# A change to a kernel

A Trainium2 kernel in raw Bass. Each change is traced through the code before it is run; then its result is given, and at the end why.

## The inputs

From the reference program:

~~~python
kernel_name = 'mk_metaformer_d4_conv_nchw128_r2_08458f'
~~~

The reference program's inputs, by name, type and shape:

~~~text
x: float32 [4, 64, 128, 128]
L0_conv_qkv_w: float32 [192, 64]
L0_conv_proj_w: float32 [64, 64]
L0_conv_proj_b: float32 [64]
L0_conv_bias_table: float32 [225, 4]
L0_ffn_gate_w: float32 [32, 64]
L0_ffn_gate_b: float32 [32]
L0_ffn_weight1: float32 [32, 65, 256]
L0_ffn_weight2: float32 [32, 257, 64]
L1_conv_gamma: float32 [64]
L1_conv_beta: float32 [64]
L1_conv_w_lbp: float32 [64, 64, 3, 3]
L1_conv_w_1x1: float32 [64, 64, 1, 1]
L1_conv_b_1x1: float32 [64]
L1_ffn_router_w: float32 [64, 8]
L1_ffn_router_b: float32 [8]
L1_ffn_expert_w: float32 [8, 64, 64]
L1_ffn_expert_b: float32 [8, 64]
L2_conv_kernel_td: float32 [64, 1, 9, 64]
L2_conv_kernel_dt: float32 [64, 1, 9, 64]
L2_conv_kernel_lr: float32 [64, 1, 9, 64]
L2_conv_kernel_rl: float32 [64, 1, 9, 64]
L2_ffn_gate_w: float32 [32, 64]
L2_ffn_gate_b: float32 [32]
L2_ffn_weight1: float32 [32, 65, 256]
L2_ffn_weight2: float32 [32, 257, 64]
L3_conv_w_d: float32 [4, 64, 1, 1, 1]
L3_conv_w_u: float32 [4, 64, 1, 3, 3]
L3_conv_w_r: float32 [4, 64, 1, 3, 3]
L3_conv_w_l: float32 [4, 64, 1, 3, 3]
L3_conv_bn_d: float32 [4, 4, 64]
L3_conv_bn_u: float32 [4, 4, 64]
L3_conv_bn_r: float32 [4, 4, 64]
L3_conv_bn_l: float32 [4, 4, 64]
L3_ffn_router_w: float32 [64, 8]
L3_ffn_router_b: float32 [8]
L3_ffn_expert_w: float32 [8, 64, 64]
L3_ffn_expert_b: float32 [8, 64]
~~~

## The kernel

This version passes the check below. Parts that the changes do not touch are left out, as marked.

~~~python
import numpy as np
import concourse.bass as bass
from concourse import mybir
from contextlib import ExitStack
FP32 = mybir.dt.float32
ALU = mybir.AluOpType
ACT = mybir.ActivationFunctionType
AX = mybir.AxisListType
B, C, H, W = 4, 64, 128, 128
S = H * W
class Link:
    def __init__(self, eng, sem):
        self.eng, self.sem, self.base, self.n = eng, sem, 0, 0
# ... lines 14 to 36 left out
    def sb(self, name, shape, dt=FP32):
        return self.ctx.enter_context(self.nc.sbuf_tensor(f"{self.stage}_{name}", shape, dt))
    def ps(self, name, shape, dt=FP32):
        return self.ctx.enter_context(self.nc.psum_tensor(f"{self.stage}_{name}", shape, dt))
    def sem(self, name):
        self.sems.append(self.nc.alloc_semaphore(name=f"{self.stage}_{name}"))
        return self.sems[-1]
def eye(pool, link, m):
    link(pool.memset(m, 0.0))
    link(pool.affine_select(out=m, in_=m, compare_op=ALU.not_equal, fill=1.0, base=0,
                            pattern=[[-1, 128]], channel_multiplier=1))
# ... lines 48 to 69 left out
def stage_window_attention(nc, x, qkv_w, proj_w, proj_b, bias_table, tok):
    WS, NH, SHIFT = 8, 4, 4
# ... lines 72 to 75 left out
    NX = 4
    SCALE = float(C // NH) ** -0.5
    EPS = 1e-6
    with ExitStack() as ctx:
# ... lines 80 to 96 left out
        cut = a.sb("cut", [128, 3, 64])
        xs = a.sb("xs", [128, NX, 8, 128])
# ... lines 99 to 121 left out
        const_ready = a.sem("const_ready")
# ... lines 123 to 125 left out
        x_in = [a.sem(f"x_in{i}") for i in range(NX)]
# ... lines 127 to 183 left out
        def _(sp):
            sp.wait_ge(zeros_ready, 1)
            for g in range(2):
# ... lines 187 to 191 left out
                for qr in range(WS):
                    src = bass.AP(bias_table.tensor, qr * 15 * NH, [[NH, 8], [15 * NH, 8], [1, 8 * NH]])
                    sp.dma_start(table[64 * g + 8 * qr:64 * g + 8 * qr + 8, :, :].rearrange(
                        "p (i j) h -> p i (j h)", i=8), src).then_inc(const_in, 16)
            def halves(i):
                return [(WS * i + SHIFT + 4 * half) % H if isinstance(i, int) else WS * i + SHIFT + 4 * half
                        for half in range(2)]
            def load(bp, i, n, k):
                sp.wait_ge(x1_ready, n + 1)
                for half, r in enumerate(halves(i)):
                    src = x[bass.ds(2 * bp, 2), :, bass.ds(r, 4), :].rearrange("g c h w -> (g c) h w")
                    sp.dma_start(xs[:, k, 4 * half:4 * half + 4, :], src).then_inc(x_in[k], 16)
# ... lines 204 to 225 left out
        def _(pool):
# ... lines 227 to 239 left out
            def normalise(u, j):
                pool.wait_ge(sum_ready, u + 1)
                p = sc[:, j % 2, :, :, :]
                r = sm[:, j % 2, 1, :, :].unsqueeze(3).to_broadcast([128, STEP, NH, 64])
                pool.tensor_tensor(p, p, r, ALU.mult).then_inc(probs_ready, 1)
# ... lines 245 to 353 left out
        def _(act):
# ... lines 355 to 391 left out
            def root(m):
                act.wait_ge(log_ready, 2 * m + 2)
                act.activation(sq[:, :, :], sq[:, :, :], ACT.Exp, scale=-0.5).then_inc(rstd_ready, 1)
            def save_turned(q, par, half):
                act.wait_ge(x1_turned, 2 * q + half + 2)
                act.wait_ge(stored[par], 32 * (q - par) + 16)
                act.activation(xt[:, par, 4 * half:4 * half + 4, :].rearrange("p r c -> p (r c)"), pL[:, :],
                               ACT.Copy).then_inc(xt_saved, 1)
# ... lines 400 to 442 left out
        def _(pe):
            pe.wait_ge(const_ready, 1)
# ... lines 445 to 493 left out
            def mean(m, half, k):
                pe.wait_ge(x_in[k], 8 * (m - k) + 32)
# ... lines 496 to 558 left out
def stage_choice_ffn(nc, stage, tok, gate_w, gate_b, weight1, weight2):
    E, K, HID = 32, 8, 256
    TS = 8
    TILE = 128 * TS
    NT = S // TILE
    EPS = 1e-5
    XR = 4
    with ExitStack() as ctx:
# ... lines 567 to 581 left out
        logits = a.sb("logits", [128, S])
        bs = a.sb("bs", [128, B * TS, 6])
        apart = a.sb("apart", [128, B * TS])
        rest = a.sb("rest", [128, B * TS])
# ... lines 586 to 591 stand in the diff
        firstf = a.sb("firstf", [128, 1])
        idf = a.sb("idf", [128, K])
        rows_at = a.sb("rows_at", [128, K], U32)
        ex = a.sb("ex", [128, K])
        zsum = a.sb("zsum", [128, 2])
        spent = a.sb("spent", [128, S // 2])
        xs = spent[:, :].rearrange("p (t b j c) -> p t b j c", t=XR, b=B, j=TS)
        val = a.sb("val", [128, K])
        rows = a.sb("rows", [128, K, C])
        rn = a.sb("rn", [128, K, C])
        rq = a.sb("rq", [128, K, C])
        rs = a.sb("rs", [128, 2, K])
# ... lines 604 to 630 left out
        const_ready = a.sem("const_ready")
        tables_ready = a.sem("tables_ready")
        gate_in = a.sem("gate_in")
        w_in = a.sem("w_in")
# ... lines 635 to 637 left out
        x_in = [a.sem(f"x_in{i}") for i in range(XR)]
# ... lines 639 to 645 left out
        logits_saved = a.sem("logits_saved")
# ... lines 647 to 669 left out
        def _(sp):
            def load(t):
                for b in range(B):
                    if t >= XR:
                        sp.wait_ge(h_turned, B * (t - XR) + b + 1)
                    sp.dma_start(xs[:, t % XR, b, :, :].rearrange("p j c -> p (j c)"),
                                 tok[b * S + t * TILE:b * S + (t + 1) * TILE, :].rearrange(
                                     "(p j) c -> p (j c)", j=TS)).then_inc(x_in[t % XR], 16)
# ... lines 678 to 684 left out
            for p in range(2):
                sp.dma_start(w1[64 * p:64 * p + 64, :, :],
                             weight1[p:E:2, 0:C, :].rearrange("q d h -> d q h")).then_inc(w_in, 16)
            sp.dma_start(b1[:, :], weight1[:, C, :]).then_inc(w_in, 16)
            for m in range(2):
                sp.dma_start(w2[:, m, :, :], weight2[:, 128 * m:128 * m + 128, :].rearrange(
                    "e h o -> h e o")).then_inc(w_in, 16)
            for b in range(B):
                sp.dma_start(b2[E * b:E * b + E, :], weight2[:, HID, :]).then_inc(w_in, 16)
        @block.gpsimd
        def _(pool):
# ... lines 696 to 698 left out
            pool.iota(first[:, :], pattern=[[0, 1]], base=0, channel_multiplier=1).then_inc(const_ready, 1)
# ... lines 700 to 709 left out
            pool.iota(trash[:, :], pattern=[[1, K]], base=B * S, channel_multiplier=K).then_inc(tables_ready, 1)
# ... lines 711 to 718 left out
            pool.wait_ge(scattered, 16 * K)
        @block.vector
        def _(dve):
            link = Link(dve, dve_done)
            dve.wait_ge(const_ready, 1)
# ... lines 724 to 729 left out
            dve.tensor_tensor(gate_rows[:, :, :], gate_rows[:, :, :], gate_mean[:, :].unsqueeze(2).to_broadcast([E, 2, C]),
                              ALU.subtract).then_inc(gate_cut, 1)
            def stats(t):
                dve.wait_ge(x_in[t % XR], 16 * B * (t // XR + 1))
                for b in range(B):
                    for j in range(TS):
                        ins = dve.bn_stats(bs[:, TS * b + j, :], xs[:, t % XR, b, j, :])
                link(ins)
                var = st[:, t % XR, :, :].rearrange("p b j -> p (b j)")
                dve.tensor_tensor(rest[:, :], bs[:, :, 2], bs[:, :, 5], ALU.add)
                link(dve.tensor_tensor(apart[:, :], bs[:, :, 1], bs[:, :, 4], ALU.subtract))
                link(dve.scalar_tensor_tensor(var, apart[:, :], C / 4.0, apart[:, :], ALU.mult, ALU.mult))
                dve.tensor_tensor(var, var, rest[:, :], ALU.add).then_inc(var_ready, 1)
            def scale(t):
                v = st[:, t % XR, :, :].rearrange("p b j -> p (b j)")
# ... lines 745 to 747 left out
                for b in range(B - 1):
                    x = xs[:, t % XR, b, :, :]
                    dve.tensor_tensor(x, x, bcast(st[:, t % XR, b, :], TS), ALU.mult).then_inc(h_ready[b], 1)
            stats(0)
            dve.wait_ge(gate_turned, 1)
            dve.tensor_copy(gate_cols[:, :], pA[:, 0:E]).then_inc(gate_ready, 1)
            stats(1)
            for t in range(NT):
# ... lines 756 to 763 stand in the diff
            link(dve.tensor_scalar(idf[:, :], idf[:, :], firstf[:, 0:1], None, ALU.add))
            dve.tensor_copy(rows_at[:, :], idf[:, :]).then_inc(at_ready, 1)
            dve.wait_ge(tables_ready, 1)
            dve.tensor_tensor(dia[:, :, :], own[:, :].unsqueeze(1).to_broadcast([128, K, E]),
                              bcast(idf[:, :], K, E), ALU.mult).then_inc(dia_ready, 1)
# ... lines 769 to 773 left out
            ids = pB[:, 0:K * E].rearrange("p (k e) -> p k e", k=K)
            link(dve.tensor_scalar(weight[:, :, :], ids, idf[:, 0:1], val[:, 0:1], ALU.is_equal, ALU.mult))
            for k in range(1, K):
# ... lines 777 to 784 left out
            dve.wait_ge(rows_in, 16 * K)
# ... lines 786 to 823 left out
            dve.wait_ge(w_in, 16 * NW)
# ... lines 825 to 830 left out
        def _(act):
            act.wait_ge(const_ready, 1)
            act.wait_ge(gate_in, 16 * NGATE)
            def root(t):
                v = st[:, t % XR, :, :].rearrange("p b j -> p (b j)")
                act.wait_ge(var_ready, t + 1)
                act.activation(v, v, ACT.Sqrt, bias=eps[:, 0:1], scale=1.0 / C).then_inc(std_ready, 1)
# ... lines 838 to 843 left out
            def save(n):
# ... lines 845 to 847 left out
                act.activation(ht[:, n % 2, :], pH[n % 2][:, :], ACT.Copy).then_inc(ht_saved, 1)
            def save_logits(t):
                act.wait_ge(gates_ready, B * t + B)
                out = logits[:, t * TILE:(t + 1) * TILE].rearrange("q (p j m) -> q m j p", j=TS // 2, m=2)
                for m in range(2):
                    act.activation(out[:, m, :, :], pL[t % 2][m][:, :].rearrange("q (j p) -> q j p", p=128), ACT.Identity,
                                   bias=gb[:, 0:1]).then_inc(logits_saved, 1)
# ... lines 855 to 875 left out
            act.activation(hid_t[:, :, :].rearrange("p m r -> p (m r)"), pH[1][:, 0:256], ACT.Copy).then_inc(hid_saved, 1)
        @block.tensor
        def _(pe):
            pe.wait_ge(const_ready, 1)
# ... lines 880 to 882 left out
            def turn(n):
                t, b = n // B, n % B
                pe.wait_ge(h_ready[b], t + 1)
                if n >= 2:
                    pe.wait_ge(ht_saved, n - 1)
                for j in range(TS // 2):
                    ins = pe.transpose(pH[n % 2][:, 128 * j:128 * j + 128],
                                       xs[:, t % XR, b, 2 * j:2 * j + 2, :].rearrange("p j c -> p (j c)"), ident[:, :])
                ins.then_inc(h_turned, 1)
            def gates(n):
                t, b = n // B, n % B
                pe.wait_ge(ht_saved, n + 1)
                if b == 0 and t >= 2:
                    pe.wait_ge(logits_saved, 2 * (t - 2) + 2)
# ... lines 897 to 909 left out
            pe.wait_ge(w_in, 16 * NW)
# ... lines 911 to 934 left out
def stage_conv_bn(nc, tok, gamma, beta, w_lbp, w_1x1, b_1x1):
    TS = 8
    TILE = 128 * TS
    R, P2 = TILE // W, W // 2
    NT = S // TILE
    EPS_LN, EPS_BN = 1e-6, 1e-5
    POOL_SCALES = (1, 3)
    with ExitStack() as ctx:
        a = Arena(nc, ctx, "cb")
        ident = a.sb("ident", [128, 128])
        halves = a.sb("halves", [128, 128])
# ... lines 946 to 957 left out
        xs = a.sb("xs", [128, B, TS, C])
# ... lines 959 to 961 left out
        stats = a.sb("stats", [128, B * NT, 6])
# ... lines 963 to 975 left out
        const_ready = a.sem("const_ready")
        w_in = a.sem("w_in")
# ... lines 978 to 980 left out
        x_in = [a.sem(f"x_in{i}") for i in range(B)]
# ... lines 982 to 1008 left out
        def over_strips(eng, body, link=None, per=0):
# ... lines 1010 to 1026 left out
        def _(sp):
# ... lines 1028 to 1042 left out
            def load(n, par):
                sp.wait_ge(sum_ready, n + 1)
                sp.dma_start(xs[:, par, :, :].rearrange("p (q j) c -> p q (j c)", j=2),
                             tokens_by_pair(n)).then_inc(r_in[par], 16)
# ... lines 1047 to 1102 left out
        def _(dve):
# ... lines 1104 to 1156 left out
            dve.tensor_tensor(sh, gam[:, 1:2], sh, ALU.subtract).then_inc(bn_ready, 1)
            def add_relu(n):
# ... lines 1159 to 1167 left out
                else:
                    for half in range(2):
                        here, there = slice(64 * half, 64 * half + 64), slice(64 - 64 * half, 128 - 64 * half)
                        ins = dve.scalar_tensor_tensor(out[here, :], p[there, :], 0.0, before[here, :], ALU.max, ALU.add)
                ins.then_inc(y_ready, 1)
            def add_rest(n):
# ... lines 1174 to 1177 left out
                dve.tensor_tensor(h[:, par, :, :].rearrange("p t c -> p (t c)"),
                                  xs[:, par, :, :].rearrange("p t c -> p (t c)"), pY[par][:, :], ALU.add).then_inc(sum_ready, 1)
# ... lines 1180 to 1185 left out
        def _(act):
            act.wait_ge(const_ready, 1)
# ... lines 1188 to 1191 left out
            def root(t, b, n):
                s = st[:, b, 1, :]
                act.wait_ge(var_ready, n + 3)
                act.activation(s, s, ACT.Sqrt, bias=eps[:, 0:1], scale=1.0 / C).then_inc(std_ready, 1)
            def save(t, b, n):
                act.wait_ge(h_turned, n + 5)
                dst = u[:, b, bass.ds(t * R, R), :].rearrange("q r (a j) -> q j r a", j=TS // 2)
                act.activation(dst, pH[b % 2][:, :].rearrange("q (j r a) -> q j r a", j=TS // 2, r=R),
                               ACT.Copy).then_inc(u_saved, 1)
# ... lines 1201 to 1204 left out
            def normalise(n):
                b, i, k = n // NT, n % NT, n % 4
                top, bottom = i == 0, i == NT - 1
# ... lines 1208 to 1225 left out
        def _(pe):
            pe.wait_ge(const_ready, 1)
# ... lines 1228 to 1236 left out
            def turn(t, b, n):
                pe.wait_ge(h_ready[b], t + 1)
                pe.wait_ge(u_saved, n + 1)
                for j in range(TS // 2):
                    ins = pe.transpose(pH[b % 2][:, 128 * j:128 * j + 128],
                                       h[:, b, 2 * j:2 * j + 2, :].rearrange("p j c -> p (j c)"), ident[:, :])
                ins.then_inc(h_turned, 1)
            pipelined(pe, NT, [(turn, 0)])
            for k in range(2):
                pe.wait_ge(mean_in, k + 1)
                pe.matmul(pC[k][:, 0:1], halves[:, :], mv[:, k:k + 1], start=True, stop=True).then_inc(mean_out, 1)
# ... lines 1248 to 1285 left out
class Beat:
    def __init__(self, n, k, q):
        self.n, self.k, self.q = n, k, q
    def plus(self, d):
        return Beat(self.n + d, (self.k + d) % 6, self.q + (self.k + d) // 6)
    def within(self, count):
        return not isinstance(self.n, int) or self.n < count
def since(eng, sem, value):
    if not isinstance(value, int) or value > 0:
        eng.wait_ge(sem, value)
def stage_top2_ffn(nc, stage, tok, router_w, router_b, expert_w, expert_b, gate_rows, rows=None, image=None):
    E = 8
    TS = 8
    J = 2 * TS
    TILE = 128 * TS
    NB = B * S // (2 * TILE)
    EPS = 1e-5
# ... lines 1303 to 1308 stand in the diff
        eps = a.sb("eps", [128, 1])
        order = a.sb("order", [128, E])
# ... lines 1311 to 1317 stand in the diff
        nm = a.sb("nm", [128, 2, J])
        h = a.sb("h", [128, 2, TS, C, 2])
        ht = a.sb("ht", [128, HR, 2, TS * 128])
        lc = a.sb("lc", [128, 2, 256])
# ... lines 1322 to 1330 left out
        el = z[:, 0, 0, 0:4 * C].rearrange("p (q c) -> p q c", q=4)
        rl = z[:, 1, 0, 0:E]
        oc = a.sb("oc", [128, 2, 512])
        y = a.sb("y", [128, 2, 2, TS, C]) if rows is None else None
# ... lines 1335 to 1338 left out
        pool_done = a.sem("pool_done")
        dve_done = a.sem("dve_done")
        const_ready = a.sem("const_ready")
# ... lines 1342 to 1348 stand in the diff
        scale_ready = a.sem("scale_ready")
        h_ready = a.sem("h_ready")
        h_turned = a.sem("h_turned")
# ... lines 1352 to 1360 left out
        gs_saved = a.sem("gs_saved")
# ... lines 1362 to 1374 left out
        def tokens(m):
            return tok[m * 2 * TILE:(m + 1) * 2 * TILE, :].rearrange("(a p j) c -> p a (j c)", a=2, j=TS)
        def tokens_of_columns(t):
            b, w0 = t * TS // W, t * TS % W
            v = tok[b * S:(b + 1) * S, :].rearrange("(r s w) c -> s r w c", s=2, w=W)
            return v[:, :, w0:w0 + TS, :].rearrange("s r t c -> s r (t c)")
        def x_of(m, i):
            if rows is None:
                return xs[:, m.k, i, :, :]
            return rows.rearrange("p c b w -> p (b w) c")[:, bass.ds(m.n * J + TS * i, TS), :]
        def y_of(m, i):
            v = y[:, m.k % 2, i, :, :] if rows is None else x_of(m, i)
# ... lines 1387 to 1410 stand in the diff
                             gs[:, m % 2, :]).then_inc(g_out[m % 2], 16)
            def spread_gates(m, i):
                sp.wait_ge(g_out[m % 2], 16 * (m // 2 + 1))
                for q in range(4):
                    since(sp, mixed, 8 * (m - 1) + 4 * i + q + 1)
                    src = gate_rows[m, 2 * q:2 * q + 2, 1024 * i:1024 * i + 1024]
                    sp.dma_start(z[:, i, q, :], src.partition_broadcast(C)).then_inc(g_in[i][q], 16)
            def store(m):
                if rows is None:
                    sp.wait_ge(y_ready, 2 * m + 2)
                    sp.dma_start(tokens(m), y[:, m % 2, :, :, :].rearrange("p a j c -> p a (j c)")).then_inc(stored[m % 2], 16)
                elif (m + 1) * J % W == 0:
                    b = m * J // W
                    sp.wait_ge(y_ready, 2 * m + 2)
                    for cs in (slice(16 * i, 16 * i + 16) for i in range(4)):
                        dst = image[b:b + 1, cs, :, :].rearrange("a c (r s) w -> s r (a c) w", s=2)
                        for s in range(2):
# ... lines 1428 to 1440 stand in the diff
                spread_gates(0, i)
                if rows is not None:
                    load_columns(7 + i)
            for n in range(NB):
                if rows is None and XR <= n + 4 < NB:
                    load(n + 4)
                if rows is not None and 2 * n + 9 < 2 * NB:
                    load_columns(2 * n + 9)
# ... lines 1449 to 1458 left out
            if rows is None:
# ... lines 1460 to 1464 left out
        def _(pool):
            link = Link(pool, pool_done)
            pool.memset(eps[:, :], EPS)
            pool.memset(rw[:, :], 0.0)
            pool.memset(h[:, :, :, :, :], 1.0)
            eye(pool, link, ident[:, :])
            pool.iota(order_i[:, :], pattern=[[-1, E]], base=E, channel_multiplier=0).then_inc(const_ready, 1)
# ... lines 1472 to 1489 stand in the diff
                    dve.wait_ge(x_in[m.k], m.q * 16 + 16)
                else:
                    dve.wait_ge(joined, 2 * m.n + 2)
                for i in range(2):
                    x = x_of(m, i)
# ... lines 1495 to 1497 left out
                dve.tensor_tensor(apart, bs[:, :, 1], bs[:, :, 4], ALU.subtract)
# ... lines 1499 to 1502 left out
            def norm(m):
                since(dve, h_ready, 2 * m.n - 2)
                s, t = sd[:, m.k % 2, :], nm[:, m.k % 2, :]
                dve.wait_ge(std_ready, m.n + 1)
                link(dve.reciprocal(s, var))
                dve.scalar_tensor_tensor(t, total, -0.5, s, ALU.mult, ALU.mult).then_inc(scale_ready, 1)
# ... lines 1509 to 1515 left out
            def route(m):
                for i in range(2):
                    dve.wait_ge(logits_turned, 2 * m.n + i + 1)
                    v = pX[i][:, 256:512].rearrange("p (s q e) -> p q s e", s=2, q=4)[:, :, :, 0:E]
                    dve.tensor_copy(lg[:, TS * i:TS * i + TS, :].rearrange("p (q s) e -> p q s e", q=4), v).then_inc(lg_saved, 1)
                dve.wait_ge(lg_saved, 2 * m.n + 2)
                pick(0)
                flat = lg[:, :, :].rearrange("p t e -> p (t e)")
                link(dve.scalar_tensor_tensor(flat, one[:, 0, :, :].rearrange("p t e -> p (t e)"), -BIG, flat, ALU.mult, ALU.add))
                pick(1)
                dve.tensor_tensor(ex[:, :], mx[:, 1, :], mx[:, 0, :], ALU.subtract).then_inc(gap_ready, 1)
            def gate(m):
                dve.wait_ge(gap_exp, m.n + 1)
                link(dve.tensor_scalar(gt[:, 0, :], ex[:, :], 1.0, None, ALU.add))
                dve.reciprocal(gt[:, 0, :], gt[:, 0, :])
                link(dve.tensor_tensor(one[:, 1, :, :], one[:, 1, :, :], bcast(ex[:, :], J, E), ALU.mult))
                link(dve.tensor_tensor(one[:, 0, :, :], one[:, 0, :, :], one[:, 1, :, :], ALU.add))
                since(dve, gates_turned, m.n - 1)
                dve.tensor_tensor(gates[:, m.k % 2, :, :].rearrange("p e j -> p j e"), one[:, 0, :, :],
                                  bcast(gt[:, 0, :], J, E), ALU.mult).then_inc(gates_ready, 1)
# ... lines 1536 to 1540 left out
            def beat(n):
                weigh(n, 0, [0, 1])
                if n.plus(1).within(NB):
                    gate(n.plus(1))
                weigh(n, 0, [2, 3])
                if n.plus(3).within(NB):
                    stats(n.plus(3))
                weigh(n, 1, range(4))
                if n.plus(2).within(NB):
                    route(n.plus(2))
# ... lines 1551 to 1563 stand in the diff
        def _(act):
            act.wait_ge(const_ready, 1)
            def root(m):
                act.wait_ge(var_ready, m.n + 1)
                act.activation(mom[:, 2, :], mom[:, 2, :], ACT.Sqrt, bias=eps[:, 0:1], scale=1.0 / C).then_inc(std_ready, 1)
            def normalise(m, i):
                act.wait_ge(scale_ready, m.n + 1)
                since(act, h_turned, 4 * m.n + 2 * i - 2)
                x = x_of(m, i)
                for j in range(TS):
                    at = slice(TS * i + j, TS * i + j + 1)
                    ins = act.activation(h[:, i, j, 0:C - 1, :], bcast(x[:, j, 0:C - 1], C - 1, 2), ACT.Identity,
                                         bias=nm[:, m.k % 2, at], scale=sd[:, m.k % 2, at])
                ins.then_inc(h_ready, 1)
            def save_turned(m, i):
                since(act, z_ready, 8 * m.n - 24 + 4 * i + 4)
                for s in range(2):
                    act.wait_ge(h_turned, 4 * m.n + 2 * i + s + 1)
                    act.activation(ht[:, m.k % HR, i, 512 * s:512 * s + 512], pT[s][:, :], ACT.Copy).then_inc(ht_saved, 1)
            def save_logits(m, i):
                act.wait_ge(logits_ready, 2 * m.n + i + 1)
                since(act, logits_turned, 2 * m.n + i - 1)
                act.activation(lc[:, i, :], pX[i][:, 0:256], ACT.Copy).then_inc(lc_saved, 1)
            def save_gates(m):
                act.wait_ge(gates_turned, m.n + 1)
                since(act, g_out[m.k % 2], m.q * 48 + 16 * (m.k // 2))
                act.activation(gs[:, m.k % 2, :], pT[0][:, 0:128], ACT.Copy).then_inc(gs_saved, 1)
            def gap(m):
                act.wait_ge(gap_ready, m.n + 1)
                act.activation(ex[:, :], ex[:, :], ACT.Exp).then_inc(gap_exp, 1)
            def save_mixed(m, i):
                act.wait_ge(mixed, 8 * m.n + 4 * i + 4)
                since(act, out_ready, 2 * m.n + i - 1)
                act.activation(oc[:, i, :], pO[i][:, :], ACT.Copy).then_inc(oc_saved, 1)
            def finish(m, i):
# ... lines 1599 to 1602 left out
                act.activation(y_of(m, i), pY[i][:, :].rearrange("p (q s c) -> p q s c", q=4, s=2),
                               ACT.Copy).then_inc(y_ready, 1)
            def beat(n):
# ... lines 1606 to 1609 left out
                if n.plus(1).within(NB):
                    save_gates(n.plus(1))
                if due:
                    normalise(m, 1)
                    save_turned(m, 0)
                save_mixed(n, 0)
                if due:
                    save_turned(m, 1)
                    for i in range(2):
                        save_logits(m, i)
                if n.plus(3).within(NB):
                    root(n.plus(3))
                save_mixed(n, 1)
                finish(n, 0)
# ... lines 1624 to 1645 stand in the diff
            pe.wait_ge(const_ready, 1)
            pe.wait_ge(b_in, 16 * 2)
            def turn(m, i):
                pe.wait_ge(h_ready, 2 * m.n + i + 1)
                for s in range(2):
                    since(pe, ht_saved, 4 * m.n + 2 * i + s - 1)
                    if i == 0 and s == 0:
                        since(pe, gs_saved, m.n - 1 if isinstance(m.n, int) and m.n < 2 else m.n)
                    for j in range(4):
                        ins = pe.transpose(pT[s][:, 128 * j:128 * j + 128],
                                           h[:, i, 4 * s + j, :, :].rearrange("p c d -> p (c d)"), ident[:, :])
                    ins.then_inc(h_turned, 1)
            def logits(m, i):
# ... lines 1659 to 1669 left out
            def turn_gates(m, last_turned):
                pe.wait_ge(gates_ready, m.n + 1)
                since(pe, gs_saved, m.n)
                pe.wait_ge(ht_saved, last_turned)
                pe.transpose(pT[0][:, 0:128], gates[:, m.k % 2, :, :].rearrange("p e j -> p (e j)"),
                             ident[:, :]).then_inc(gates_turned, 1)
# ... lines 1676 to 1685 left out
            def add_rest(m, i):
                since(pe, y_ready, 2 * m.n + i - 1)
                pe.matmul(pY[i][:, :], ident[:, :], x_of(m, i).rearrange("p (s q) c -> p q s c", s=2), start=True, stop=False)
# ... lines 1689 to 1691 left out
                                    start=False, stop=(q == 3))
                ins.then_inc(out_ready, 1)
            def route(m):
                for i in range(2):
# ... lines 1696 to 1707 stand in the diff
                mix(n, 0, n.plus(1) if n.plus(1).within(NB) else None)
                if due:
                    for i in range(2):
                        turn(m, i)
                    route(m)
                mix(n, 1)
# ... lines 1714 to 1721 stand in the diff
    TILE = 128 * TS
    R, P2 = TILE // W, W // 2
    NT = S // TILE
    KW = 9
    PAD = 2
    EPS = 1e-6
    STEPS = H - 1
# ... lines 1729 to 1731 left out
    with ExitStack() as ctx:
# ... lines 1733 to 1739 left out
        xs = a.sb("xs", [128, B, TS, C])
# ... lines 1741 to 1753 left out
        const_ready = a.sem("const_ready")
# ... lines 1755 to 1758 left out
        x_in = [a.sem(f"x_in{i}") for i in range(B)]
# ... lines 1760 to 1819 left out
        def _(sp):
# ... lines 1821 to 1825 left out
            with sp.Fori(0, NT) as t:
                for b in range(B):
                    sp.wait_ge(centered, B * t + b + 1)
                    sp.dma_start(xs[:, b, :, :], tok[bass.ds(b * S + t * TILE, TILE), :].rearrange(
                        "(p j) c -> p j c", j=TS)).then_inc(x_in[b], 16)
            def load(w0, buf):
                for c in range(2):
                    for m in range(2):
                        sp.dma_start(xw[:, buf, c, m, :, :], block_rows(c, w0)[:, m, :, :]).then_inc(w_loaded[buf], 16)
# ... lines 1835 to 1853 left out
        def _(pool):
# ... lines 1855 to 1868 left out
            pool.sem_inc(const_ready, 1)
# ... lines 1870 to 1960 left out
        def _(act):
# ... lines 1962 to 1966 left out
            def root(t, b, n):
                s = st[:, b, 1, :]
                act.wait_ge(var_ready, n + 3)
                act.activation(s, s, ACT.Sqrt, bias=eps[:, 0:1], scale=1.0 / C).then_inc(std_ready, 1)
            def save(t, b, n):
                act.wait_ge(h_turned, n + 5)
                dst = y[:, b, bass.ds(t * R, R), :].rearrange("q r (a j) -> q j r a", j=TS // 2)
# ... lines 1974 to 1999 left out
            def pack(i, buf, first):
                for s in range(BL):
                    r, par = BL * i + s, (FIRST[3] + s) % 2
                    for c in range(2):
# ... lines 2004 to 2006 left out
                        act.activation(packed[par][c][:, :, :], row[par][c][:, :, PAD:PAD + P2],
                                       ACT.Copy).then_inc(pack_ready[c], 1)
            over_blocks(act, pack)
        @block.tensor
        def _(pe):
            pe.wait_ge(const_ready, 1)
# ... lines 2013 to 2025 left out
            def turn(t, b, n):
                pe.wait_ge(h_ready[b], t + 1)
                pe.wait_ge(u_saved, n + 1)
                for j in range(TS // 2):
                    ins = pe.transpose(pH[b % 2][:, 128 * j:128 * j + 128],
                                       h[:, b, 2 * j:2 * j + 2, :].rearrange("p j c -> p (j c)"), ident[:, :])
                ins.then_inc(h_turned, 1)
# ... lines 2033 to 2056 left out
def stage_spread(nc, tok, w_d, w_dirs, bns, y, windows):
    IT = 4
    NC = 8
    TS = 8
    NT = W // TS
    NV = 3 * IT
    LOADS, BANDS = 2, 3
    R = H // 2
# ... lines 2065 to 2067 left out
    ITS = 4 * IT
    GROUPS = C // NC
    with ExitStack() as ctx:
# ... lines 2071 to 2079 left out
        xs = work[:, 0:2048].rearrange("p (n t c) -> p n t c", n=B, t=TS)
# ... lines 2081 to 2092 left out
        const_ready = a.sem("const_ready")
# ... lines 2094 to 2101 left out
        x_in = [a.sem(f"x_in{i}") for i in range(B)]
# ... lines 2103 to 2113 left out
        y_done = a.sem("y_done")
        x_ready = [a.sem(f"x_ready{i}") for i in range(NC)]
        conv_ready = [a.sem(f"conv_ready{i}") for i in range(NC)]
        relu_ready = [a.sem(f"relu_ready{i}") for i in range(NC)]
        round_done = [a.sem(f"round_done{i}") for i in range(NC // 2)]
# ... lines 2119 to 2125 left out
        def channel(g, q):
            return y[:, NC * g + q, :, :].rearrange("p b w -> p (b w)")
        def place(i, q):
            return x[:, (q, q, 8 + q if q < 4 else q - 4, 4 + q)[i // IT], :]
# ... lines 2130 to 2139 left out
        def spans(j, step, around=False):
            n = (32, 16, 8)[j // IT]
            s = (0, SHIFTS[j % IT] // 8, -(SHIFTS[j % IT] // 16))[j // IT]
            lo, hi = (0, n) if around else (max(0, -step), min(n, n - step))
            turn = (step + s) % n
            cut = n - turn if turn else n
# ... lines 2146 to 2151 stand in the diff
                sp.dma_start(taps[:, d, :, :], w_dirs[d].rearrange("i c a k m -> c i (a k m)")).then_inc(taps_in, 16)
            for d in range(4):
                sp.dma_start(raw_bn[:, d, :, :, :].rearrange("p i k c -> p (i k c)"),
                             bns[d].rearrange("i k c -> (i k c)").partition_broadcast(128)).then_inc(p_in, 16)
            sp.dma_start(raw_d[:, :, :].rearrange("p i c -> p (i c)"),
                         w_d.rearrange("i c a k m -> (i c a k m)").partition_broadcast(128)).then_inc(p_in, 16)
# ... lines 2158 to 2160 left out
            with sp.Fori(0, NT) as t:
                for b in range(B):
                    sp.wait_ge(centered, B * t + b + 1)
                    for q in range(2):
                        sp.dma_start(xs[halves[q], b, :, :].rearrange("p (i w) c -> p i (w c)", w=2),
                                     tokens(b, t, q)).then_inc(x_in[b], 16)
            def load_band(g, j):
                slot = j % LOADS
                for q in range(2):
                    for lo, hi in row_parts(j):
                        row = (lo + (SHIFTS[j] // 2 if j < IT else 0)) % R
                        at = ((j * (C + 1) + NC * g) * 4 + q) * 2 * R + row
                        src = bass.AP(windows.tensor, at, [[1, hi - lo], [2 * R, 4 * NC], [1, R]])
                        sp.dma_start(hankel[R * q + lo:R * q + hi, slot, :].rearrange("p (k m) -> p k m", m=R),
                                     src).then_inc(band_in[slot], 16)
# ... lines 2176 to 2182 left out
        def _(pool):
# ... lines 2184 to 2195 left out
            pool.sem_inc(const_ready, 1)
# ... lines 2197 to 2200 left out
            def center(t, b, n):
# ... lines 2202 to 2204 left out
                pool.tensor_tensor(h[:, b, :, :], xs[:, b, :, :], bcast(st[:, b, 0, :], TS),
                                   ALU.subtract).then_inc(centered, 1)
            pipelined(pool, NT, [(center, 3)])
            def turn_over(g, j):
                pool.wait_ge(band_in[j % LOADS], g * loads_before(j % LOADS, NV) + loads_before(j % LOADS, j + 1))
                last = NV * g + j - BANDS
                if last >= 0:
                    for q in range(NC - 4, NC):
                        pool.wait_ge(conv_ready[q], 2 * (ITS * (last // NV) + IT + last % NV + 1))
                src = hankel[:, j % LOADS, :].rearrange("p (q n) -> p q n", q=NC)[:, :, 0:3 * R]
                dst = band[:, (NV * g + j) % BANDS, :, :, :].rearrange("p q k m -> p q (k m)")
# ... lines 2216 to 2236 stand in the diff
        @block.vector
        def _(dve):
            link = Link(dve, dve_done)
            dve.wait_ge(vs_clear, 1)
# ... lines 2241 to 2261 left out
            def total(t, b, n):
                dve.wait_ge(x_in[b], 32 * (t + 1))
                dve.tensor_reduce(st[:, b, 0, :], xs[:, b, :, :], AX.X, ALU.add).then_inc(total_ready, 1)
# ... lines 2265 to 2281 left out
            def add(g, i, q):
# ... lines 2283 to 2285 left out
                if i in (2 * IT - 1, 3 * IT - 1):
                    lanes, low = ((16, 2), (8, 4))[i // IT - 1]
                    src, inc = (v.rearrange("p (b m s k) -> p s b m k", b=2 * B, s=2, m=lanes) for v in (old, rel))
                    dst = new.rearrange("p (b m s k) -> p s b m k", b=2 * B, s=2, m=lanes)
# ... lines 2290 to 2294 left out
                if crossed:
                    for here in range(2):
                        ins = dve.tensor_tensor(new[halves[here], :], old[halves[here], :], rel[halves[1 - here], :], ALU.add)
                    return ins
                return dve.tensor_tensor(new, old, rel, ALU.add)
            for g in range(GROUPS):
                for i in range(ITS):
                    for q in range(NC):
                        dve.wait_ge(relu_ready[q], ITS * g + i + 1)
                        if g > 0 and i == 0 and q >= 4:
                            dve.wait_ge(y_done, NC * (g - 1) + q - 4 + 1)
                        if g > 0 and i == 2 * IT - 1 and q < 4:
                            dve.wait_ge(y_done, NC * (g - 1) + q + 4 + 1)
# ... lines 2308 to 2313 stand in the diff
            act.wait_ge(p_in, 16 * 5)
            var = raw_bn[:, :, :, 3, :]
            act.activation(var, var, ACT.Sqrt, bias=eps[:, 1:2]).then_inc(bn_std, 1)
            def square(t, b, n):
# ... lines 2318 to 2320 left out
            def root(t, b, n):
                s = st[:, b, 1, :]
                act.wait_ge(var_ready, n + 3)
                act.activation(s, s, ACT.Sqrt, bias=eps[:, 0:1], scale=1.0 / C).then_inc(std_ready, 1)
# ... lines 2325 to 2332 left out
            def relu(g, i, q, out, rows_out, rows_in):
                c = NC * g + q
                return act.activation(out[rows_out, :], pC[q][rows_in, :], ACT.Relu, bias=par[rows_in, c, BI + i:BI + i + 1],
                                      scale=par[rows_in, c, SC + i:SC + i + 1])
            for g in range(GROUPS):
                for i in range(ITS):
                    for q in range(NC):
                        act.wait_ge(conv_ready[q], 2 * (ITS * g + i + 1))
                        if aside(i, q):
                            relu(g, i, q, side[:, q // 4, :], halves[0], halves[1])
                            ins = relu(g, i, q, side[:, q // 4, :], halves[1], halves[0])
# ... lines 2344 to 2349 stand in the diff
            pe.wait_ge(y_ready, B * NT + 4)
            pe.wait_ge(rest_ready, B * NT + 4)
            MINUS, MIDDLE, PLUS = range(3)
            AT = ((2, 1, 0), (0, 2, 1))
            def rounds(i):
                if i == 3 * IT:
                    back = spans(i - IT, -1, True)
                    here = [(0, 8, 0)]
                    return [[(0, 1, MIDDLE, here), (1, 0, MIDDLE, back)],
                            [(0, 0, PLUS, here), (1, 1, PLUS, [(0, 7, 0)])],
# ... lines 2360 to 2364 left out
            def one_round(g, i, pair, r):
                j = i - IT
                low = (2, 4, 8)[j // IT]
                for q in (2 * pair, 2 * pair + 1):
                    if r == 0:
                        pe.wait_ge(x_ready[q], ITS * g + i)
# ... lines 2371 to 2392 left out
            for g in range(GROUPS):
                for i in range(IT):
                    for q in range(NC):
                        if ITS * g + i > 0:
                            pe.wait_ge(x_ready[q], ITS * g + i)
# ... lines 2398 to 2404 left out
def build_program(nc, p, out):
    PICKS = 4 * 32 * 8
    tok = nc.dram_tensor("tokens", (B * S + PICKS, C), FP32, kind="Internal").ap()
    gate_rows = nc.dram_tensor("gate_rows", (32, 8, 2048), FP32, kind="Internal").ap()
# ... lines 2409 to 2415 left out
    windows = nc.dram_tensor("windows", (12, C + 1, 4, H), FP32, kind="Internal").ap()
# ... lines 2417 to 2436 left out
~~~

## The check

Each version is built for the chip and then run in the instruction-level simulator with its race detector on. The run must end, and the outputs must be finite and agree with the reference within bounds. A version can fail by a data race, a semaphore race, a deadlock, NaN or inf, wrong values, a read of memory that it has not written, or a refusal by the build. The simulator fills memory that was never written with NaN and refuses most reads of bytes that still belong to an earlier tile.

## Change 1, to the kernel above

~~~diff
--- before.py
+++ after.py
@@ -586,6 +586,7 @@
         st = a.sb("st", [128, XR, B, TS])
         ht = a.sb("ht", [128, 2, 512])
         top = a.sb("top", [128, K])
+        tops = a.sb("tops", [128, 2, K])
         neg_max = a.sb("neg_max", [128, 1])
         at = a.sb("at", [128, K], U32)
         first = a.sb("first", [128, 1], I32)
@@ -756,8 +757,11 @@
                 scale(t)
                 if t + 2 < NT:
                     stats(t + 2)
-            dve.wait_ge(logits_saved, 2 * NT)
-            link(dve.max(top[:, :], logits[:, :]))
+            for i, (t0, t1) in enumerate(((0, NT - 3), (NT - 3, NT))):
+                dve.wait_ge(logits_saved, 2 * t1)
+                found_tops = dve.max(tops[:, i, :], logits[:, t0 * TILE:t1 * TILE])
+            link(found_tops)
+            link(dve.max(top[:, :], tops[:, :, :].rearrange("p i k -> p (i k)")))
             dve.tensor_scalar(neg_max[:, :], top[:, 0:1], -1.0, None, ALU.mult).then_inc(top_ready, 1)
             link(dve.max_index(at[:, :], top[:, :], logits[:, :]))
             link(dve.tensor_copy(idf[:, :], at[:, :]))
@@ -1303,6 +1307,7 @@
     BIG = 1e30
     XR = 6
     HR = 3
+    XC = 1
     with ExitStack() as ctx:
         a = Arena(nc, ctx, stage)
         ident = a.sb("ident", [128, 128])
@@ -1311,7 +1316,7 @@
         order_i = a.sb("order_i", [128, E], mybir.dt.int32)
         rw = a.sb("rw", [128, 32])
         ew = a.sb("ew", [128, 4, C])
-        xs = a.sb("xs", [128, XR, 2, TS, C] if rows is None else [128, TS, C])
+        xs = a.sb("xs", [128, XR, 2, TS, C] if rows is None else [128, XC, TS, C])
         bs = a.sb("bs", [128, J, 6])
         mom = a.sb("mom", [128, 4, J])
         sd = a.sb("sd", [128, 2, J])
@@ -1342,7 +1347,7 @@
         w_in = a.sem("w_in")
         b_in = a.sem("b_in")
         w_cut = a.sem("w_cut")
-        x_in = [a.sem(f"x_in{i}") for i in range(XR if rows is None else 1)]
+        x_in = [a.sem(f"x_in{i}") for i in range(XR if rows is None else XC)]
         joined = a.sem("joined")
         var_ready = a.sem("var_ready")
         std_ready = a.sem("std_ready")
@@ -1387,24 +1392,15 @@
             return v.rearrange("p (s q) c -> p q s c", s=2)
         @block.sync
         def _(sp):
-            sp.wait_ge(const_ready, 1)
-            sp.dma_start(rw[:, 0:E],
-                         router_w.unsqueeze(1).to_broadcast([C, 2, E])).then_inc(w_in, 16)
-            sp.dma_start(rl, router_w[C - 1:C, :].rearrange("a e -> (a e)").partition_broadcast(128)).then_inc(w_in, 16)
-            for q in range(4):
-                two = expert_w[2 * q:2 * q + 2, :, :]
-                sp.dma_start(ew[:, q, :], two.rearrange("a d c -> d a c")).then_inc(w_in, 16)
-                sp.dma_start(el[:, q, :],
-                             two[:, C - 1, :].partition_broadcast(C)).then_inc(w_in, 16)
             def load(m):
                 since(sp, out_ready, 2 * (m - XR) + 2)
                 sp.dma_start(xs[:, m % XR, :, :, :].rearrange("p a j c -> p a (j c)"),
                              tokens(m)).then_inc(x_in[m % XR], 16)
             def load_columns(t):
-                since(sp, joined, t)
+                since(sp, joined, t - XC + 1)
                 for s in range(2):
-                    sp.dma_start(xs[H // 2 * s:H // 2 * (s + 1), :, :].rearrange("p t c -> p (t c)"),
-                                 tokens_of_columns(t)[s]).then_inc(x_in[0], 16)
+                    sp.dma_start(xs[H // 2 * s:H // 2 * (s + 1), t % XC, :, :].rearrange("p t c -> p (t c)"),
+                                 tokens_of_columns(t)[s]).then_inc(x_in[t % XC], 16)
             def keep_gates(m):
                 sp.wait_ge(gs_saved, m + 1)
                 sp.dma_start(gate_rows[m, :, :].rearrange("e (j p) -> (e j) p", p=128),
@@ -1428,13 +1424,29 @@
                             src = rows[H // 2 * s:H // 2 * (s + 1), cs, b:b + 1, :].rearrange("p c a w -> p c (a w)")
                             sp.dma_start(dst[s], src).then_inc(stored[0], 16)
             if rows is None:
-                for m in range(XR):
+                for m in range(3):
                     load(m)
+            else:
+                load_columns(0)
+            sp.wait_ge(const_ready, 1)
+            sp.dma_start(rw[:, 0:E],
+                         router_w.unsqueeze(1).to_broadcast([C, 2, E])).then_inc(w_in, 16)
+            sp.dma_start(rl, router_w[C - 1:C, :].rearrange("a e -> (a e)").partition_broadcast(128)).then_inc(w_in, 16)
+            for q in range(4):
+                two = expert_w[2 * q:2 * q + 2, :, :]
+                sp.dma_start(ew[:, q, :], two.rearrange("a d c -> d a c")).then_inc(w_in, 16)
+                sp.dma_start(el[:, q, :],
+                             two[:, C - 1, :].partition_broadcast(C)).then_inc(w_in, 16)
+            if rows is None:
+                for m in range(3, XR):
+                    load(m)
+            else:
+                load_columns(1)
             sp.wait_ge(w_cut, 1)
             sp.dma_start(rw[126:127, 0:E], router_b.rearrange("(a e) -> a e", a=1)).then_inc(b_in, 16)
             sp.dma_start(ew[126:128, :, :], expert_b.rearrange("(q a) c -> a q c", a=2)).then_inc(b_in, 16)
             if rows is not None:
-                for t in range(7):
+                for t in range(2, 7):
                     load_columns(t)
             keep_gates(0)
             for i in range(2):
@@ -1472,18 +1484,20 @@
             if rows is not None:
                 def join(m):
                     for i in range(2):
-                        pool.wait_ge(x_in[0], 64 * m.n + 32 * i + 32)
-                        pool.tensor_tensor(x_of(m, i), x_of(m, i), xs[:, :, :], ALU.add).then_inc(joined, 1)
+                        t = 2 * m.n + i
+                        pool.wait_ge(x_in[t % XC], 32 * (t // XC) + 32)
+                        pool.tensor_tensor(x_of(m, i), x_of(m, i), xs[:, t % XC, :, :], ALU.add).then_inc(joined, 1)
                 over_beats(pool, join)
         @block.vector
         def _(dve):
             link = Link(dve, dve_done)
             dve.wait_ge(const_ready, 1)
             link(dve.tensor_copy(order[:, :], order_i[:, :]))
-            dve.wait_ge(w_in, 16 * 10)
-            link(dve.tensor_tensor(rw[:, 0:E], rw[:, 0:E], rl, ALU.subtract))
-            dve.tensor_scalar(rw[:, 0:E], rw[:, 0:E], 0.5, None, ALU.mult)
-            dve.tensor_tensor(ew[:, :, :], ew[:, :, :], el, ALU.subtract).then_inc(w_cut, 1)
+            def cut_weights():
+                dve.wait_ge(w_in, 16 * 10)
+                link(dve.tensor_tensor(rw[:, 0:E], rw[:, 0:E], rl, ALU.subtract))
+                dve.tensor_scalar(rw[:, 0:E], rw[:, 0:E], 0.5, None, ALU.mult)
+                dve.tensor_tensor(ew[:, :, :], ew[:, :, :], el, ALU.subtract).then_inc(w_cut, 1)
             total, apart, var, rest = (mom[:, i, :] for i in range(4))
             def stats(m):
                 if rows is None:
@@ -1551,13 +1565,18 @@
                 if n.plus(3).within(NB):
                     norm(n.plus(3))
             first = Beat(0, 0, 0)
-            for i in range(2):
-                stats(first.plus(i))
-                norm(first.plus(i))
+            if rows is not None:
+                cut_weights()
+            stats(first)
+            norm(first)
+            if rows is None:
+                cut_weights()
+            stats(first.plus(1))
+            norm(first.plus(1))
+            route(first)
+            gate(first)
             stats(first.plus(2))
-            route(first)
             norm(first.plus(2))
-            gate(first)
             route(first.plus(1))
             over_beats(dve, beat)
         @block.scalar
@@ -1624,22 +1643,26 @@
                 if due:
                     gap(m)
                 finish(n, 1)
-            def prepare(m, gates_of=None):
-                for i in range(2):
-                    normalise(m, i)
-                    save_turned(m, i)
-                if gates_of:
-                    save_gates(gates_of)
-                for i in range(2):
-                    save_logits(m, i)
             first = Beat(0, 0, 0)
+            second = first.plus(1)
             root(first)
-            prepare(first)
-            root(first.plus(1))
+            normalise(first, 0)
+            root(second)
+            save_turned(first, 0)
+            normalise(first, 1)
+            save_turned(first, 1)
+            for i in range(2):
+                save_logits(first, i)
+            normalise(second, 0)
+            gap(first)
+            save_turned(second, 0)
+            save_gates(first)
+            normalise(second, 1)
+            save_turned(second, 1)
+            for i in range(2):
+                save_logits(second, i)
             root(first.plus(2))
-            gap(first)
-            prepare(first.plus(1), first)
-            gap(first.plus(1))
+            gap(second)
             over_beats(act, beat)
         @block.tensor
         def _(pe):
@@ -1696,12 +1719,6 @@
                     logits(m, i)
                 for i in range(2):
                     turn_logits(m, i)
-            def prepare(m, gates_of=None):
-                for i in range(2):
-                    turn(m, i)
-                if gates_of:
-                    turn_gates(gates_of, 4 * m.n + 3)
-                route(m)
             def beat(n):
                 m = n.plus(2)
                 due = m.within(NB)
@@ -1714,8 +1731,15 @@
                 for i in range(2):
                     add_rest(n, i)
             first = Beat(0, 0, 0)
-            prepare(first)
-            prepare(first.plus(1), first)
+            second = first.plus(1)
+            for i in range(2):
+                turn(first, i)
+            route(first)
+            turn(second, 0)
+            turn_gates(first, 4 + 1)
+            pe.wait_ge(gs_saved, 1)
+            turn(second, 1)
+            route(second)
             over_beats(pe, beat)
 def stage_sweeps(nc, tok, kernels):
     TS = 8
@@ -2146,6 +2170,11 @@
             parts = [(p, e) for p, e in ((lo, min(hi, cut)), (max(lo, cut), hi)) if p < e]
             return [(p, e, (p + turn) % n) for p, e in parts]
         halves = (slice(0, R), slice(R, 128))
+        AT_END = {"pool": (0, 3, 6), "vector": (1, 4, 7), "scalar": (2, 5)}
+        def quarters(g, q):
+            src = place(ITS - 1, q).rearrange("p (b s m k) -> p s b m k", b=B, s=2, m=8)
+            dst = channel(g, q).rearrange("p (b m s k) -> p s b m k", b=B, s=2, m=8)
+            return [(dst[halves[there], here], src[halves[here], there]) for here in range(2) for there in range(2)]
         @block.sync
         def _(sp):
             for d in range(3):
@@ -2216,21 +2245,19 @@
                 pool.tensor_copy(dst, src[:, :, ::-1]).then_inc(band_ready, 1)
             def put_back(g, q):
                 pool.wait_ge(x_ready[q], ITS * (g + 1))
-                src = place(ITS - 1, q).rearrange("p (b s m k) -> p s b m k", b=B, s=2, m=8)
-                dst = channel(g, q).rearrange("p (b m s k) -> p s b m k", b=B, s=2, m=8)
-                for here in range(2):
-                    for there in range(2):
-                        ins = pool.tensor_copy(dst[halves[there], here], src[halves[here], there])
-                        if here == 0 or there == 0:
-                            link(ins)
+                for n, (dst, src) in enumerate(quarters(g, q)):
+                    ins = pool.tensor_copy(dst, src)
+                    if n < 3:
+                        link(ins)
                 ins.then_inc(y_done, 1)
-                pool.wait_ge(y_done, NC * g + q + 1)
+                if g < GROUPS - 1:
+                    pool.wait_ge(y_done, NC * g + q + 1)
             for j in range(BANDS):
                 turn_over(0, j)
             for g in range(GROUPS):
                 for j in range(BANDS, NV):
                     turn_over(g, j)
-                for q in range(NC):
+                for q in range(NC) if g < GROUPS - 1 else AT_END["pool"]:
                     put_back(g, q)
                     if g < GROUPS - 1 and q in (3, 5, 7):
                         turn_over(g + 1, (q - 3) // 2)
@@ -2308,6 +2335,11 @@
                         if i in (2 * IT - 1, 3 * IT - 1) and q >= 4:
                             dve.wait_ge(x_ready[q - 4], ITS * g + i + 1)
                         add(g, i, q).then_inc(x_ready[q], 1)
+                        if g == GROUPS - 1 and i == ITS - 1 and q in AT_END["vector"]:
+                            dve.wait_ge(x_ready[q], ITS * GROUPS)
+                            for dst, src in quarters(g, q):
+                                ins = dve.tensor_copy(dst, src)
+                            ins.then_inc(y_done, 1)
         @block.scalar
         def _(act):
             act.wait_ge(const_ready, 1)
@@ -2344,6 +2376,11 @@
                         else:
                             ins = relu(g, i, q, pC[q], slice(0, 128), slice(0, 128))
                         ins.then_inc(relu_ready[q], 1)
+            for q in AT_END["scalar"]:
+                act.wait_ge(x_ready[q], ITS * GROUPS)
+                for dst, src in quarters(GROUPS - 1, q):
+                    ins = act.activation(dst, src, ACT.Copy)
+                ins.then_inc(y_done, 1)
         @block.tensor
         def _(pe):
             pe.wait_ge(const_ready, 1)
~~~

### Trace

**Step 1. Hunks in order.**
- choice_ffn: adds `tops` [128,2,K] and splits the DVE `max` over `logits` into two ranges, waiting on `logits_saved`.
- top2: adds `XC = 1`. `xs` in the rows form becomes [128,1,TS,C], and `x_in` has XC entries.
- top2 SP: the first loads move ahead of the `const_ready` wait, the weight loads follow, and `load_columns` indexes by `t % XC`.
- top2 Pool: `join` computes `t` and indexes `x_in` and `xs` by it.
- top2 DVE: `cut_weights` becomes a function, and the prologue is reordered.
- top2 ACT and PE: the prologues are reordered, with one added `gs_saved` wait.
- spread: adds `AT_END` and `quarters`. The last group's copies into `y` are divided over Pool, DVE and ACT, and one Pool wait on `y_done` is dropped.

**Step 2. The split maximum.** NT = 16384/1024 = 16. The ranges are tiles 0..12 (13312 columns, wait 26) and 13..15 (3072 columns, wait 32). `save_logits(t)` increments twice per tile and ACT is the only incrementer, so 26 means that tiles 0..12 are written. ACT may still write tiles 13..15 during the first `max`, but those columns are disjoint. Each `max` writes 8 values into its own row of `tops`, so all 16 are written. `link(found_tops)` waits on the second one. The first is older on the DVE, whose queue is strict FIFO, and the passing `bn_stats` loop links only its last instruction in the same way. The top 8 of the two top-8 lists are the global top 8. `max_index` still reads all of `logits`, after the wait of 32. The growth is 64 bytes per partition.

**Step 3. SP order in top2, no rows.** Loads 0, 1, 2 write `xs` slots 0..2 and need no constant. `rw` is memset by Pool before `const_ready`, and its DMA stays behind that wait. The `w_in` count is 1+1+8 = 10, matching `16 * 10`. `rl` and `el` lie in `z`; `spread_gates` overwrites `z` only after SP's `w_cut` wait. Is anything circular? DVE stats(0) needs load 0, norm(0) needs ACT root(0), then `cut_weights` needs `w_in`. SP sends all of these before its `w_cut` wait, so there is no cycle.

**Step 4. SP order with rows.** `load_columns(0)`: since(0), no wait. `load_columns(1)`: joined >= 1, given by Pool's join of t=0 after `x_in[0]` reaches 32. DVE runs `cut_weights` first, then stats(0) at joined >= 2. SP passes `w_cut` and loads t=2..6, each waiting joined >= t, and joins advance one per load. stats(1) needs joined 4, from t=2 and 3. The old wait was `joined, t`; the new `t - 1 + 1` equals it. Join's wait, 32t+32 with t=2m+i, equals the old 64m+32i+32. Values at t=0, 7, 63 are 32, 256, 2048, the same as before.

**Step 5. Indexing with t.** Can `x_in[t % XC]` be built where `m.n` is a loop expression? `Beat.within` and `since` both allow a non-integer n, and `x_of` uses `bass.ds(m.n * J + TS * i, TS)`. If `over_beats` hands Pool such an n, `t % 1` must reduce to a plain 0 for a Python list index. Mathematically the result is 0. The definition of `over_beats` is left out, and no printed line says how an expression folds. This remains a build risk, not a shown fault.

**Step 6. ACT, PE and DVE prologues, first beat.** ACT: root(0); normalise(0,0) at scale_ready 1; root(1) at var_ready 2. DVE reaches stats(1) after norm(0) and `cut_weights`, which need nothing later from ACT. PE passes b_in 32 once `w_cut` lets SP send it. save_turned(0,0) takes h_turned 1, 2; normalise(0,1); save_turned(0,1) takes 3, 4. PE route(0), ACT save_logits(0) and DVE route(0) follow. stats(1) overwrites `mom` only after norm(0), by the wait in its `link(ins)`. norm(1) writes sd[1] and nm[1], apart from slot 0, which normalise(0,1) may still read.

**Step 7. Second beat, where gates and turns share pT[0].** ACT normalise(1,0) waits h_turned 2, then gap(0). PE turn(1,0) waits ht_saved 3 and 4 and gives h_turned 5, 6. DVE gate(0) waits gap_exp 1. PE `turn_gates(first, 4 + 1)` waits gates_ready 1 and ht_saved 5. Count 5 is ACT's copy of pT[0] from turn(1,0), so the overwrite is ordered. ACT gives ht_saved 6, then save_gates waits gates_turned 1 and gives gs_saved 1. Can turn(1,1) overwrite the gates first? Its waits ht_saved 5 and 6 alone would allow it, but its own wait h_ready 4 counts normalise(1,1), which ACT issues after save_gates, and the added `pe.wait_ge(gs_saved, 1)` also stands before it. The circle is open: ACT save_turned(1,0) and save_gates need only turn(1,0) and turn_gates, which PE issues before waiting.

**Step 8. Third statistics.** DVE stats(2) follows gate(0). norm(2) waits h_ready 2 and std_ready 3. ACT root(2) follows save_logits(1,1), which needs logits_ready 4 and logits_turned 2. PE route(1) can use lg_saved 2 from route(0), already issued. DVE route(1) comes after norm(2); ACT gap(1) comes after root(2) and waits for it. `ex` is overwritten by route(1) only after gate(0) has read it, in two linked DVE instructions. In beat 0, turn(2,0) waits gs_saved 2, unchanged.

**Step 9. Last copies of spread.** AT_END lists 0,3,6 / 1,4,7 / 2,5: all eight channels once. For q=1, DVE waits x_ready[1] = ITS*GROUPS, which its own just-issued add completes. ACT and Pool wait the same totals. Slot `4 + q` at i=15 is private to q, so later adds do not overwrite a source. The four pairs have shape [64, b=4, m=8, k=8] on both sides and cover both halves and both s. These are SBUF copies of one input, at partition starts 0 or 64; ACT and DVE may read and write SBUF. The four destinations are disjoint, so no wait is needed between them.

**Step 10. y_done.** At the last g, DVE waits reach at most NC*(g-1)+8 = NC*g, met by Pool's earlier groups. Last-group increments come only after a final x_ready[q], which DVE gives after those waits at i=0 and i=7. So three incrementers do not confuse any printed wait. Pool's dropped wait guarded nothing printed after it. The stage's closing lines are left out, so how they join the engines is not visible.

**Step 11. Weighing.** No printed line gives a race, a cycle or a wrong value. The riskiest new access is PE's turn(1,1) overwriting pT[0] after the gate transpose, closed by `pe.wait_ge(gs_saved, 1)`. The open risk is a build refusal at `x_in[t % XC]` if the expression does not fold to an integer. The forecast is a pass, with H as the alternative.

Verdict before the run: it passes the check (chance of passing: 62 in 100).

### Result

The version passed the check.

## Why change 1 passed

A near version deadlocked:

~~~text
DeadlockException: Deadlock detected!
simulate(): machine quiescent with 41 timeline(s) still parked — deadlock:
  core 0 I-40807: parked on SemWait { wait: SyncWait { sync_type: semaphore, id: 105, ant_name: Some("t3_w_cut"), wait_mode: sem_ge_imm, wait_value: Some(1), wait_reg: None }, receive_overhead_ns: 0 }
  core 0 I-41682: parked on SemWait { wait: SyncWait { sync_type: semaphore, id: 106, ant_name: Some("t3_x_in0"), wait_mode: sem_ge_imm, wait_value: Some(64), wait_reg: None }, receive_overhead_ns: 35 }
[cut]
~~~

From that version to this one:

~~~diff
--- before.py
+++ after.py
@@ -1441,9 +1441,11 @@
                 for m in range(3, XR):
                     load(m)
+            else:
+                load_columns(1)
             sp.wait_ge(w_cut, 1)
             sp.dma_start(rw[126:127, 0:E], router_b.rearrange("(a e) -> a e", a=1)).then_inc(b_in, 16)
             sp.dma_start(ew[126:128, :, :], expert_b.rearrange("(q a) c -> a q c", a=2)).then_inc(b_in, 16)
             if rows is not None:
-                for t in range(1, 7):
+                for t in range(2, 7):
                     load_columns(t)
             keep_gates(0)
@@ -1564,7 +1566,10 @@
                     norm(n.plus(3))
             first = Beat(0, 0, 0)
+            if rows is not None:
+                cut_weights()
             stats(first)
             norm(first)
-            cut_weights()
+            if rows is None:
+                cut_weights()
             stats(first.plus(1))
             norm(first.plus(1))
~~~

With `rows`, the easiest place to break is the start of the top-2 stage, where three queues meet.

DVE's `stats` waits `joined, 2 * m.n + 2`, so the first one needs two joins. Join 1 (t = 1) waits for `x_in[0]` at 32 + 32 = 64, and only `load_columns(1)` supplies the second 32. The SP queue must therefore issue that load without needing anything that DVE does after `stats(first)`.

In the near version, `load_columns(1)` stood after `sp.wait_ge(w_cut, 1)`, while `cut_weights()`, the only code that increments `w_cut`, stood after `stats(first)` and `norm(first)`. The message shows both ends: I-40807 parked on `t3_w_cut` >= 1, and I-41682 parked on `t3_x_in0` >= 64. They are likely SP's wait and Pool's second join; the message names no engines. DVE waiting for `joined` 2 closes the circle.

The passing version opens the circle twice. `load_columns(1)` precedes the `w_cut` wait and needs only `joined` 1, from the first load. With `rows`, `cut_weights()` precedes `stats(first)` and needs only the ten weight DMAs, which SP issues earlier. By the printed waits either change alone would break this cycle (not run). The rule comes from the code: a queue held at a wait issues nothing behind it.

On a chip. No chip run of this version is shown, and a pass in the simulator leaves that open.

The trace in hindsight. The forecast was right. Step 4 decided it: it follows `load_columns(1)` to `joined` 1, places `cut_weights` before stats(0), and so covers the very circle in which the near version hung. Step 3 does the same for the form without `rows`, where load 0 alone feeds `stats(first)`.



The result settles the doubt of step 5: the build accepted `x_in[t % XC]`. How `over_beats` hands over its index stays unprinted. Step 10 left the closing lines of the spread stage open; the pass shows no fault there in the simulator, though those lines remain unseen. Step 8 rests in part on the left-out bodies of `logits` and `turn_logits`.

To carry over. When loads move across a wait on one queue and the work that satisfies that wait moves on another, count how many loads the consumer's first step needs, and check that all of them are issued before the wait or that the wait's increment does not depend on that step.
